# A change to a kernel

A Trainium2 kernel in Tile for eight cores. Each change is traced through the code before it is run; then its result is given, and at the end why.

## The inputs

From the reference program:

~~~python
kernel_name = 'mk_prb_d2_jaxref_r8_5742ad'
~~~

The reference program's inputs, by name, type and shape, before any split over the cores:

~~~text
L0_attn_X: bfloat16 [2, 1024, 512]
L0_attn_Wq: bfloat16 [512, 512]
L0_attn_Wk: bfloat16 [512, 128]
L0_attn_Wv: bfloat16 [512, 128]
L0_attn_Wo: bfloat16 [512, 512]
L0_ffn_W: bfloat16 [512, 512]
L0_ffn_bias: bfloat16 [512]
L0_ffn_A: bfloat16 [16, 16, 512]
L0_ffn_Bf: bfloat16 [16, 512, 16]
L0_ffn_coeffs: bfloat16 [16]
L0_ffn_scales: bfloat16 [16]
L1_attn_bv_q: bfloat16 [4, 128]
L1_attn_bv_k: bfloat16 [4, 128]
L1_attn_bv_v: bfloat16 [4, 128]
L1_ffn_router_w: bfloat16 [512, 16]
L1_ffn_router_b: bfloat16 [16]
L1_ffn_router_bias: bfloat16 [16]
L1_ffn_ew1: bfloat16 [16, 512, 128]
L1_ffn_eb1: bfloat16 [16, 128]
L1_ffn_ew2: bfloat16 [16, 512, 128]
L1_ffn_eb2: bfloat16 [16, 128]
L1_ffn_ew3: bfloat16 [16, 128, 512]
L1_ffn_eb3: bfloat16 [16, 512]
L1_ffn_sw1: bfloat16 [512, 256]
L1_ffn_sb1: bfloat16 [256]
L1_ffn_sw2: bfloat16 [512, 256]
L1_ffn_sb2: bfloat16 [256]
L1_ffn_sw3: bfloat16 [256, 512]
L1_ffn_sb3: bfloat16 [512]
~~~

## The kernel

This version passes the check below. Parts that the changes do not touch are left out, as marked.

~~~python
from contextlib import ExitStack
import ml_dtypes
import numpy as np
import concourse.bass as bass
from concourse import mybir
F32 = mybir.dt.float32
BF16 = mybir.dt.bfloat16
I32 = mybir.dt.int32
ALU = mybir.AluOpType
ACTF = mybir.ActivationFunctionType
AX = mybir.AxisListType
GROUPS = [list(range(8))]
NEG = -1.0e30
SHIFT = 300.0
def input_shard_spec():
    eight = ("core_a", "core_b", "hbm")
    return {"L0_ffn_W": (eight, None), "L0_ffn_Bf": (None, eight, None)}
def _tables():
    j = np.arange(64)
    inv = 1.0 / 10000.0 ** (np.arange(8, dtype=np.float32) / 8)
    rope = np.zeros((8, 2, 128, 32), np.float32)
    small = np.zeros((8, 2, 128, 16), np.float32)
# ... lines 23 to 25 left out
    for r in range(8):
        for g in range(2):
# ... lines 28 to 34 left out
            key = np.tile(np.arange(8), 2)
# ... lines 36 to 64 left out
def kernel(tc, ins, outs):
# ... lines 66 to 70 left out
    ET = mybir.EngineType
    with ExitStack() as ctx:
        cst = ctx.enter_context(tc.tile_pool(name="cst", bufs=1))
        wk = ctx.enter_context(tc.tile_pool(name="wk", bufs=2))
        pp = ctx.enter_context(tc.tile_pool(name="pp", bufs=5))
        psS = ctx.enter_context(tc.tile_pool(name="psS", bufs=2, space=bass.MemoryType.PSUM))
        psM = ctx.enter_context(tc.tile_pool(name="psM", bufs=2, space=bass.MemoryType.PSUM))
        psO = ctx.enter_context(tc.tile_pool(name="psO", bufs=1, space=bass.MemoryType.PSUM))
        psY = ctx.enter_context(tc.tile_pool(name="psY", bufs=1, space=bass.MemoryType.PSUM))
        ctx.enter_context(tc.manual_schedule(engines={ET.PE, ET.DVE, ET.Activation, ET.SP, ET.Pool}))
        pid = nc.sync.partition_id()
        def sb(shape, dt, name, tag=None, bufs=1):
            return cst.tile(shape, dt, name=name, tag=tag or name, bufs=bufs)
        early = tc.tile_pool(name="early", bufs=1)
        ea = early.__enter__()
        late = []
        def eb(shape, dt, name, tag=None, bufs=1):
            return ea.tile(shape, dt, name=name, tag=tag or name, bufs=bufs)
        def lb(shape, dt, name, tag=None, bufs=1):
            if not late:
                early.__exit__(None, None, None)
                late.append(ctx.enter_context(tc.tile_pool(name="late", bufs=1, reuse_waits="tile")))
            return late[0].tile(shape, dt, name=name, tag=tag or name, bufs=bufs)
        def mtile(shape, dt):
            return psM.tile(shape, dt, name="m", tag="m")
        heavy = []
        def load(out_ap, in_ap, depth=None):
            ins_ = sp.dma_start(out=out_ap, in_=in_ap)
            if depth:
                if len(heavy) >= depth:
                    tc.add_manual_dep(
                        ins_.ins, heavy[-depth].ins.name,
                        mybir.DependencyInfo(mybir.DependencyClass.Sync, mybir.DependencyReason.DATA), reason="queue depth")
                heavy.append(ins_)
            return ins_
# ... lines 106 to 113 left out
        def load_x(g):
            for b in range(2):
                sp.dma_start(
                    out=xq[g][64 * b : 64 * b + 64, :], in_=xr[bass.ds(pid, 1), b, 64 * g : 64 * g + 64, :].rearrange("o i d -> (o i) d"))
# ... lines 118 to 138 left out
        def clear_kq(g):
            dve.memset(ks[g][:], 0.0)
            dve.memset(ks[g][:, :, 16:18], 1.0)
            dve.memset(qs[g][:], 0.0)
        def clear_v(g, eng):
            eng.memset(vp[g][:], 0.0)
            eng.memset(vp[g][:, :, :, :, 16:17], 1.0)
# ... lines 146 to 149 left out
        def warm(n):
            wp = psS.tile([128, 2, 512], F32, name="S", tag="S")
            for i in range(n):
                pe.matmul(wp[:, i % 2, :], wz[:, 0:128], wz[:], start=True, stop=True, skip_group_check=True)
        def dm(n, place="Y"):
            wp = (psY if place == "Y" else psO).tile([128, 512], F32, name="dm", tag=place)
            for i in range(n):
                pe.matmul(wp[:], *((wo[:, 1, 0:128], wo[:, 0, :]) if L else (wz[:, 0:128], wz[:])), start=True, stop=True, skip_group_check=True)
        L = {}
# ... lines 159 to 183 left out
        def ln_bn(x_ap, name):
            st = wk.tile([128, 6], F32, name=name + "_st")
            dve.bn_stats(out=st[:], in_=x_ap)
            return st
        def ln_rs(st, name):
            mv = wk.tile([128, 2], F32, name=name + "_mv")
            dve.bn_aggr(out=mv[:], in_=st[:])
            ve = wk.tile([128, 1], F32, name=name + "_ve")
            dve.tensor_scalar(out=ve[:], in0=mv[:, 1:2], scalar1=1e-5, scalar2=None, op0=ALU.add)
            rs = wk.tile([128, 1], F32, name=name + "_rs")
            pool.tensor_tensor(out=rs[:], in0=ve[:], in1=nhalf[:], op=ALU.pow)
            return mv, rs
        def ln_stats(x_ap, name):
            return ln_rs(ln_bn(x_ap, name), name)
        def ln_apply(x_ap, out_ap, mv, rs):
            dve.tensor_scalar(out=out_ap, in0=x_ap, scalar1=mv[:, 0:1], scalar2=rs[:], op0=ALU.subtract, op1=ALU.mult)
        def xn_transpose(g):
            tp = mtile([128, 4, 128], BF16)
            xv = xn[g][:].rearrange("p (c k) -> p k c", k=4)
            for c in range(4):
                pe.transpose(tp[:, c, :], xv[:, c, :], ident[:])
            act.copy(out=xnT[g][:], in_=tp[:])
        def do_rope(src, n, g, outs4, name, hold=None):
            cosA = rope[:, 32 * g : 32 * g + 16]
            sinA = rope[:, 32 * g + 16 : 32 * g + 32]
            t1 = ea.tile([128, n, 16], F32, name=name + "_t1", tag="rt1", bufs=2)
            t2 = ea.tile([128, n, 16], F32, name=name + "_t2", tag="rt2", bufs=2)
# ... lines 211 to 213 left out
            dve.tensor_tensor(out=t2[:, :, 8:16], in0=s3[:, :, 0:8], in1=sinA[:, 8:16].unsqueeze(1).to_broadcast([128, n, 8]), op=ALU.mult)
            if hold is not None:
                hold.append(lambda: outs4(t1, t2))
                return
            outs4(t1, t2)
        def kv_proj(g):
            kv = mtile([128, 2, 128], F32)
            for n in range(2):
                for c in range(4):
                    pe.matmul(kv[:, n, :], xnT[g][:, c, :], wkv[:, n, c, :], start=(c == 0), stop=(c == 3))
            return kv
        def k_rope(g, kv):
            def fin(t1, t2):
                dve.tensor_tensor(out=ks[g][:, :, 0:16], in0=t1[:], in1=t2[:], op=ALU.add)
            do_rope(kv[:, 0, :], 8, g, fin, "rk")
            act.copy(out=vown[g][:], in_=kv[:, 1, :])
        def k_transpose(g):
            tp = mtile([128, 2, 128], BF16)
            for h in range(2):
                pe.transpose(tp[:, h, :], ks[g][:, 4 * h : 4 * h + 4, :].rearrange("p k d -> p (k d)"), ident[:])
            act.copy(out=kown[g][:], in_=tp[:])
        def kv_gather(g):
            with tc.collective(replica_groups=GROUPS, shared_outs=[kg[g][:], vg[g][:]], sems=2) as cc:
                i1 = cc.remote_dma_broadcast_einops(
                    kg[g][:].rearrange("p r h i -> p r (h i)"), kown[g][:].rearrange("p h i -> p (h i)"),
                    remote_sem=cc.sems[0], repeat="R p f -> S p R f")
                i2 = cc.remote_dma_broadcast_einops(
                    vg[g][:], vown[g][:], remote_sem=cc.sems[1], repeat="R (k r) f -> S (R r) k f", sizes={"r": 16})
                cc.wait_inc(cc.sems[0], i1, acquire=[kg[g][:]])
                cc.wait_inc(cc.sems[1], i2, acquire=[vg[g][:]])
        def k_unpack(g, b, hs=(0, 1)):
            for h in hs:
                dve.tensor_copy(
                    out=kr[g][:, b, h].rearrange("p k r i -> p r k i"),
                    in_=kg[g][:, :, h, 64 * b : 64 * b + 64].rearrange("p r (k i) -> p r k i", k=4))
        def v_unpack(g):
            dve.tensor_copy(
                out=vp[g][:, :, :, :, 0:16].rearrange("p b k h d -> p (b k) h d"),
                in_=vg[g][:].rearrange("p k (h d) -> p k h d", d=16))
        def q_transpose(g, dst, h, eng):
            tp = mtile([128, 4, 128], BF16)
            for gg in range(4):
                pe.transpose(tp[:, gg, :], qs[g][:, h, gg, :, :].rearrange("p s d -> p (s d)"), ident[:])
            if eng is act:
                act.copy(out=dst[:, h], in_=tp[:])
            else:
                dve.tensor_copy(out=dst[:, h], in_=tp[:])
        def q_proj(g):
            qp = (psO, psY)[g].tile([128, 512], F32, name="qp", tag="OY"[g])
            for c in range(4):
                pe.matmul(qp[:], xnT[g][:, c, :], wq[:, c, :], start=(c == 0), stop=(c == 3))
            return qp
        def q_rope(g, qp, hold=None):
            def fin(t1, t2):
                for h in range(2):
                    o4 = qs[g][:, h, :, :, 0:16].rearrange("p g s d -> p s g d")
                    a4 = t1[:, 16 * h : 16 * h + 16, :].rearrange("p (s g) d -> p s g d", s=4)
                    b4 = t2[:, 16 * h : 16 * h + 16, :].rearrange("p (s g) d -> p s g d", s=4)
                    dve.tensor_tensor(out=o4, in0=a4, in1=b4, op=ALU.add)
            do_rope(qp[:], 32, g, fin, "rq", hold)
        def first_keys():
            for s in range(4):
                rows = slice(32 * s, 32 * s + 32)
                dve.tensor_copy(
                    out=kz[rows, :, s, :].rearrange("p h (b r) -> p h b r", b=2),
                    in_=kg[0][rows, :, :, :].rearrange("p r h (b i) -> p h b r i", b=2)[:, :, :, :, 0])
        def shift_scores(g):
            S = mtile([128, 8, 64], F32)
            pe.matmul(
                S[:].rearrange("p a (s k) -> p (a s) k", s=4), ident[:],
                maskb[:, 16 * g : 16 * g + 16].unsqueeze(1).to_broadcast([128, 32, 16]),
                start=True, stop=False, skip_group_check=True)
            for hg in range(8):
                pe.matmul(
                    S[:, hg, :], qT0[g][:, hg // 4, hg % 4, :], kz[:, hg // 4].rearrange("p s k -> p (s k)"),
                    start=False, stop=True, skip_group_check=True)
            return S
        def shift_write(g, h, S):
            hs = slice(4 * h, 4 * h + 4)
            dve.tensor_reduce(
                out=cmax[g][:, hs], in_=S[:, hs].rearrange("p a (s k) -> p a s k", s=4), axis=AX.X, op=ALU.max)
            dve.tensor_scalar(
                out=qs[g][:, h, :, :, 16], in0=cmax[g][:, hs], scalar1=SHIFT, scalar2=-1.0, op0=ALU.add, op1=ALU.mult)
# ... lines 297 to 313 left out
        def ffn_a():
            wps = mtile([128, 2], F32)
            for c in range(2):
                pe.matmul(wps[:, c : c + 1], er[:, c * 128 : (c + 1) * 128], cwf[:], start=True, stop=True)
            dve.tensor_copy(out=wer[:], in_=wps[:])
        def ffn_b():
            tpb = mtile([128, 2, 64], BF16)
            for c in range(2):
                pe.transpose(tpb[:, c, :], bfs[:, 8 * c : 8 * c + 8, :].rearrange("o e r -> o (e r)"), ident[0:64, 0:64])
            for c in range(2):
                dve.tensor_scalar(out=bft[:, c, :], in0=tpb[:, c, :], scalar1=wer[:, c : c + 1], scalar2=None, op0=ALU.mult)
# ... lines 325 to 343 left out
        def ffn_x(g, half):
            fp = mtile([128, 256], F32)
            cs = slice(256 * half, 256 * half + 256)
            for c in range(4):
                pe.matmul(fp[:].rearrange("p (r o) -> p r o", r=4), xnT[g][:, c, :], wfg[:, 4 * half : 4 * half + 4, c, :], start=(c == 0), stop=(c == 3))
            dve.tensor_tensor(out=xF[g][:, cs], in0=fp[:], in1=xF[g][:, cs], op=ALU.add)
# ... lines 350 to 393 left out
        D = 4
# ... lines 395 to 419 left out
        for ep in range(8):
# ... lines 421 to 424 left out
        for n, (o, i) in enumerate(big):
            load(o, i, D)
            if n >= 3 and small:
                load(*small.pop(0))
        al = eb([128, 3, 4], F32, "al")
# ... lines 430 to 434 left out
        def bind_0():
            dve.scalar_tensor_tensor(
                out=ab[:], in0=bvT[:].rearrange("p n h -> p (n h)"), scalar=-1.0, in1=bvT[:].rearrange("p n h -> p (n h)"), op0=ALU.mult, op1=ALU.max)
        def bind_a():
            ap_ = mtile([128, 12], F32)
            pe.matmul(ap_[:], onesq[:], ab[:], start=True, stop=True)
            dve.tensor_copy(out=al[:].rearrange("p n h -> p (n h)"), in_=ap_[:])
            sg = eb([128, 2, 4], F32, "sg")
            dve.tensor_scalar(out=sg[:], in0=bvT[:, 0:2, :], scalar1=0.0, scalar2=2.0, op0=ALU.is_ge, op1=ALU.mult)
            dve.tensor_scalar(out=sg[:], in0=sg[:], scalar1=-1.0, scalar2=None, op0=ALU.add)
            qk2 = eb([128, 4], F32, "qk2")
            cst_scale = float(128.0**-0.5 * 4.0 * 0.5 / (128.0 * 128.0))
            dve.tensor_tensor(out=qk[:], in0=sg[:, 0, :], in1=sg[:, 1, :], op=ALU.mult)
            dve.tensor_tensor(out=qk2[:], in0=al[:, 0, :], in1=al[:, 1, :], op=ALU.mult)
            dve.scalar_tensor_tensor(out=qk[:], in0=qk[:], scalar=cst_scale, in1=qk2[:], op0=ALU.mult, op1=ALU.mult)
        def bind_b():
            sgv = eb([128, 512], F32, "sgv")
            dve.tensor_scalar(out=sgv[:], in0=bvB[:], scalar1=0.0, scalar2=2.0, op0=ALU.is_ge, op1=ALU.mult)
            alv = eb([128, 4], F32, "alv")
            dve.tensor_scalar(out=alv[:], in0=al[:, 2, :], scalar1=0.5 / 128.0, scalar2=None, op0=ALU.mult)
            dve.scalar_tensor_tensor(
                out=vbB[:], in0=sgv[:].rearrange("p (h d) -> p h d", h=4), scalar=-1.0,
                in1=alv[:].unsqueeze(2).to_broadcast([128, 4, 128]), op0=ALU.add, op1=ALU.mult)
# ... lines 458 to 463 left out
        def q0w(G, k):
            q0 = 16 * (k - 4 * G) if k >= 4 * G else 0
            return q0, 64 - q0
        def offsets(u):
            offs = [0]
            for b, h, k in u["items"]:
                offs.append(offs[-1] + 4 * q0w(u["G"], k)[1])
            return offs
        def unit_s(u):
            G, sp2 = u["G"], u["sp2"]
            offs = offsets(u)
            S = psS.tile([128, 2, 512], F32, name="S", tag="S")
# ... lines 476 to 485 left out
            P = pp.tile([128, 2, 512], BF16, name=tag, tag=tag, bufs=2 if u["shared"] else 5)
# ... lines 487 to 489 left out
            while n < len(u["items"]):
                b, h, k = u["items"][n]
                m = n + 1
                if k >= 4 * G:
                    q0, w = q0w(G, k)
                    while m < len(u["items"]) and u["items"][m][2] == k:
                        m += 1
                    v = P[:, :, offs[n] : offs[m]].rearrange("p s (g w) -> p s g w", w=w)[:, :, :, 0:16]
                    Pl[id(u)] = dve.tensor_tensor(out=v, in0=v, in1=mD.unsqueeze(1).unsqueeze(1).to_broadcast([128, 2, 4 * (m - n), 16]), op=ALU.min)
                n = m
        def pair_pv(pair, bsel, last=False):
            G = pair[0]["G"]
            offs = offsets(pair[0])
            O = Ot[(G, bsel)]
            first = True
            for n, (b, h, k) in enumerate(pair[0]["items"]):
# ... lines 506 to 508 left out
                for u in pair:
                    P = Pt[id(u)]
                    for s2 in range(2):
                        s = 2 * u["sp2"] + s2
                        m = pe.matmul(
                            O[32 * s : 32 * s + 32, h, :, q0:64], vp[k // 4][:, b, k % 4, 4 * h + s, :],
                            P[:, s2, offs[n] : offs[n + 1]].rearrange("p (g w) -> p g w", g=4),
                            start=(h == 0 and k == 0), stop=last, skip_group_check=True)
                        if first:
                            tc.add_manual_dep(
# ... lines 519 to 521 left out
        def o_copy(G, b):
            if G not in oT:
                oT[G] = sb([128, 2, 4, 2, 64], BF16, f"oT{G}")
            dve.tensor_copy(out=oT[G][:, :, :, b, :], in_=Ot[(G, b)][:])
        def norm_steps(G):
            hold = {}
            def ntile(shape, dt):
                if G == 0:
                    return mtile(shape, dt)
                return psS.tile(shape, dt, name="Sn", tag="S")
            def a():
# ... lines 533 to 537 left out
                rd = wk.tile([128, 8, 4], F32, name="rd", bufs=1)
                dve.reciprocal(out=rd[:], in_=t5[:, :, :, 16])
                On = wk.tile([128, 512], BF16, name="On", bufs=1)
# ... lines 541 to 545 left out
                cl = wk.tile([128, 8, 4], F32, name="cl", bufs=1)
                dve.tensor_scalar(out=cl[:], in0=rd[:], scalar1=1e-30, scalar2=1e34, op0=ALU.max, op1=ALU.min)
                hold["rd"], hold["cl"] = rd, cl
            def t():
                onT = wk.tile([128, 4, 128], BF16, name="onT", bufs=1)
                tq = ntile([128, 4, 128], BF16)
                for c in range(4):
                    pe.transpose(tq[:, c, :], hold["On"][:, c * 128 : (c + 1) * 128], ident[:])
                dve.tensor_copy(out=onT[:], in_=tq[:])
                hold["t"] = onT
            def okay():
                rd, cl = hold["rd"], hold["cl"]
                dve.tensor_tensor(out=cl[:], in0=cl[:], in1=rd[:], op=ALU.is_equal)
                okp = wk.tile([128, 1], F32, name="okp", bufs=1)
                dve.tensor_reduce(out=okp[:], in_=cl[:].rearrange("p a b -> p (a b)"), axis=AX.X, op=ALU.min)
                hold["okp"] = okp
            def true_max():
                mx = [wk.tile([128, 8, 4], F32, name=nm, bufs=1) for nm in ("rd", "cl")]
                zp = pp.tile([128, 2, 4, 4, 32], BF16, name="tmz", tag="P4", bufs=2)
                for hg in range(8):
                    h, gg = hg // 4, hg % 4
                    for s in range(4):
                        rows = slice(32 * s, 32 * s + 32)
                        for kgp in range(G + 1):
                            M = mtile([128, 512], F32)
# ... lines 571 to 588 left out
                for b in range(2):
                    O = psO.tile([128, 2, 4, 64], F32, name="tmO", tag="O")
                    for h in range(2):
                        for k in range(4 * G + 4):
                            q0, w = q0w(G, k)
                            for s in range(4):
                                rows = slice(32 * s, 32 * s + 32)
                                S = mtile([128, 512], F32)
                                pe.matmul(
                                    S[:, 0 : 4 * w].rearrange("p (g w) -> p g w", g=4), kr[k // 4][rows, b, h, k % 4].rearrange("p r i -> p (r i)"),
                                    qT[G][rows, h, :, 64 * b + q0 : 64 * b + 64], start=True, stop=True, skip_group_check=True)
                                P = zp[:, flip % 2].rearrange("p g s d -> p (g s d)")
                                flip += 1
                                act.activation(out=P[:, 0 : 4 * w], in_=S[:, 0 : 4 * w], func=ACTF.Exp, scale=0.25)
                                if k >= 4 * G:
                                    v = P[:, 0 : 4 * w].rearrange("p (g w) -> p g w", w=w)[:, :, 0:16]
                                    dve.tensor_tensor(out=v, in0=v, in1=mD.unsqueeze(1).to_broadcast([128, 4, 16]), op=ALU.min)
                                pe.matmul(
                                    O[rows, h, :, q0:64], vp[k // 4][:, b, k % 4, 4 * h + s, :], P[:, 0 : 4 * w].rearrange("p (g w) -> p g w", g=4),
                                    start=(h == 0 and k == 0), stop=(h == 1 and k == 4 * G + 3), skip_group_check=True)
                    dve.tensor_copy(out=oT[G][:, :, :, b, :], in_=O[:])
            def pm(half):
                cs = slice(256 * half, 256 * half + 256)
                if G == 0:
                    hold["px", half] = mtile([128, 256], F32)[:]
                else:
                    hold["px", half] = ntile([128, 256], F32)[:]
                for c in range(4):
                    pe.matmul(hold["px", half], hold["t"][:, c, :], wo[:, c, cs], start=(c == 0), stop=(c == 3))
            def pa(half):
                cs = slice(256 * half, 256 * half + 256)
                if half == 0:
                    hold["st"] = wk.tile([128, 2, 6], F32, name="ln1_st")
                dve.tensor_tensor(out=x1[G][:, cs], in0=hold["px", half], in1=xF[G][:, cs], op=ALU.add)
                dve.bn_stats(out=hold["st"][:, half, :], in_=x1[G][:, cs])
            return dict(a=a, t=t, ok=okay, tm=true_max, p0=lambda: (pm(0), pa(0)), p1=lambda: (pm(1), pa(1)),
                        pq=lambda: (pm(0), pm(1), pa(0), pa(1)), hold=hold)
        k1r, v1g, p1h = {}, {}, []
        okall = sb([128, 2, 8], BF16, "okall")
        def layer1_steps(G):
            hd = {}
            if G == 0:
                p1h.append(lb([128, 8, 2, 4, 64], BF16, "p1"))
            p1 = p1h[0]
            def ln():
                hd["st"] = ln_rs(L[G]["hold"]["st"], "ln1")
            def ap():
                xn1 = wk.tile([128, 512], BF16, name="xn1")
                ln_apply(x1[G][:], xn1[:], *hd["st"])
                hd["xn1"] = xn1
            def trp():
                x1P = lb([128, 4, 128], BF16, f"x1P_{G}")
                tp = mtile([128, 4, 128], BF16)
                xv = hd["xn1"][:].rearrange("p (c k) -> p k c", k=4)
                for c in range(4):
                    pe.transpose(tp[:, c, :], xv[:, c, :], ident[:])
                dve.tensor_copy(out=x1P[:], in_=tp[:])
                hd["x1P"] = x1P
            def tr():
                xn1 = hd["xn1"]
                x1F = lb([128, 514], BF16, f"x1T_{G}")
                pool.tensor_copy(out=x1F[:, 512:514], in_=L[G]["hold"]["okp"][:].to_broadcast([128, 2]))
                x1T = x1F[:, 0:512].rearrange("p (h i) -> p h i", h=4)
                tp = mtile([128, 4, 128], BF16)
                for c in range(4):
                    pe.transpose(tp[:, c, :], xn1[:, c * 128 : (c + 1) * 128], ident[:])
                act.copy(out=x1T, in_=tp[:])
                v1 = lb([128, 512], BF16, f"v1_{G}")
                dve.tensor_tensor(out=v1[:], in0=xn1[:], in1=vbB[:].rearrange("p h d -> p (h d)"), op=ALU.mult)
                hd["v1"] = v1
                hd["x1T"] = x1T
                k1F = lb([128, 8, 514], BF16, f"k1g_{G}", "kA", 1)
                k1g = k1F[:, :, 0:512].rearrange("p r (h i) -> p r h i", h=4)
                hd["k1F"] = k1F
                v1g[G] = lb([128, 8, 512], BF16, f"v1g_{G}")
                hd["k1g"] = k1g
                v1 = hd["v1"]
                with tc.collective(replica_groups=GROUPS, shared_outs=[k1F[:], v1g[G][:]], sems=2) as cc:
                    i1 = cc.remote_dma_broadcast_einops(
                        k1F[:], x1F[:],
                        remote_sem=cc.sems[0], repeat="R p f -> S p R f")
                    i2 = cc.remote_dma_broadcast_einops(
                        v1g[G][:], v1[:], remote_sem=cc.sems[1], repeat="R (k r) f -> S (R r) k f", sizes={"r": 16})
                    cc.wait_inc(cc.sems[0], i1, acquire=[k1F[:]])
                    cc.wait_inc(cc.sems[1], i2, acquire=[v1g[G][:]])
            def q1_scale():
                q1T = lb([128, 4, 128], BF16, f"q1T_{G}")
                hd["q1T"] = q1T
                for h in range(4):
                    dve.tensor_scalar(out=q1T[:, h, :], in0=hd["x1T"][:, h, :], scalar1=qk[:, h : h + 1], scalar2=None, op0=ALU.mult)
            def unpack(h, eng):
                if h == 0:
                    k1r[G] = lb([128, 4, 2, 4, 8, 16], BF16, f"k1r_{G}")
                k1g = hd["k1g"]
                if h == 0:
                    pool.tensor_copy(out=okall[:, G, :], in_=hd["k1F"][:, :, 512])
                for b in range(2):
                    o = k1r[G][:, h, b].rearrange("p k r i -> p r k i")
                    i = k1g[:, :, h, 64 * b : 64 * b + 64].rearrange("p r (k i) -> p r k i", k=4)
                    if eng is act:
                        act.copy(out=o, in_=i)
                    else:
                        eng.tensor_copy(out=o, in_=i)
            def router_a():
                lg = mtile([128, 16], F32)
                for c in range(4):
                    pe.matmul(lg[:], hd["x1P"][:, c, :], rw[:, c, :], start=(c == 0), stop=False)
                pe.matmul(lg[:], ident[:], rbB[:, 0, :], start=False, stop=True)
                mx = wk.tile([128, 1], F32, name="mx")
                dve.tensor_reduce(out=mx[:], in_=lg[:], axis=AX.X, op=ALU.max, negate=True)
                ex = wk.tile([128, 16], F32, name="ex")
                sm = wk.tile([128, 1], F32, name="sm")
                act.activation(out=ex[:], in_=lg[:], func=ACTF.Exp, bias=mx[:], accum_out=sm[:])
                hd["ex"], hd["sm"] = ex, sm
            def router_b():
                rs = wk.tile([128, 1], F32, name="rsm")
                dve.reciprocal(out=rs[:], in_=hd["sm"][:])
                sc = wk.tile([128, 16], F32, name="sc")
                dve.scalar_tensor_tensor(out=sc[:], in0=hd["ex"][:], scalar=rs[:], in1=rbB[:, 1, :], op0=ALU.mult, op1=ALU.add)
                dve.tensor_reduce(out=gm[G][:, 0:4], in_=sc[:].rearrange("p (g e) -> p g e", g=4), axis=AX.X, op=ALU.max)
                g8 = wk.tile([128, 8], F32, name="g8")
                dve.max(out=g8[:], in_=gm[G][:])
                pen = wk.tile([128, 4], F32, name="pen")
                dve.tensor_scalar(out=pen[:], in0=gm[G][:, 0:4], scalar1=g8[:, 1:2], scalar2=NEG, op0=ALU.is_lt, op1=ALU.mult)
                mk = wk.tile([128, 16], F32, name="mk")
                dve.tensor_tensor(
                    out=mk[:].rearrange("p (g e) -> p g e", g=4), in0=sc[:].rearrange("p (g e) -> p g e", g=4),
                    in1=pen[:].unsqueeze(2).to_broadcast([128, 4, 4]), op=ALU.add)
                e8 = wk.tile([128, 8], F32, name="e8")
                dve.max(out=e8[:], in_=mk[:])
                sel = wk.tile([128, 16], BF16, name="sel")
                dve.tensor_scalar(out=sel[:], in0=mk[:], scalar1=e8[:, 1:2], scalar2=None, op0=ALU.is_ge)
                dve.scalar_tensor_tensor(out=gt[G][:, 0:16], in0=mk[:], scalar=e8[:, 1:2], in1=sc[:], op0=ALU.is_ge, op1=ALU.mult)
                hd["sel"] = sel
                g32 = wk.tile([128, 16], F32, name="g32")
                dve.tensor_scalar(out=g32[:], in0=gt[G][:, 0:16], scalar1=0.5, scalar2=None, op0=ALU.mult)
                hd["g32"] = g32
            def slots_a():
                cp = mtile([1, 16], F32)
                pe.matmul(cp[:], ones[:], hd["sel"][:], start=True, stop=True)
                key = sb([1, 16], F32, f"key{G}")
                dve.scalar_tensor_tensor(out=key[:], in0=cp[:], scalar=0.5, in1=iota[:], op0=ALU.is_gt, op1=ALU.mult)
                v8 = wk.tile([1, 8], F32, name="v8")
                dve.max(out=v8[:], in_=key[:])
                ix = sb([1, 8], mybir.dt.uint32, f"ix{G}")
                dve.max_index(out=ix[:], in_max=v8[:], in_values=key[:])
                hd["ix"], hd["key"], hd["v8"] = ix, key, v8
                hd["e"] = {}
            def slots_b():
                more = sb([1, 1], I32, f"more{G}")
                dve.tensor_scalar(out=more[:], in0=hd["v8"][0:1, 7:8], scalar1=0.5, scalar2=None, op0=ALU.is_gt)
                hd["more"] = more
            def load_slots(base):
                ix = hd["ix"] if base == 0 else hd["ix2"]
                _, vals = nc.values_load_multi_w_load_instructions(
                    ix[0:1, :], engines=[ET.PE, ET.DVE] if base == 0 else [ET.PE], min_val=0, max_val=15,
                    skip_runtime_bounds_check_because="position found by max_index in a row of 16")
                hd["e"][base] = list(vals)
            def gates(base):
                es = hd["e"][base]
                gp = mtile([128, 8], F32)
                for j in range(8):
                    pe.matmul(gp[:, j : j + 1], idhalf[:], gt[G][:, bass.ds(es[j], 1)], start=(j == 0), stop=True, skip_group_check=True)
                gs = wk.tile([128, 8], F32, name="gs", tag=f"gs{base}", bufs=1)
                dve.tensor_copy(out=gs[:], in_=gp[:])
                hd[("gs", base)] = gs
            def yinit():
                tg = mtile([32, 128], BF16)
                pe.transpose(tg[:], gt[G][:], ident[:])
                gT = wk.tile([32, 128], BF16, name="gT")
                dve.tensor_copy(out=gT[:], in_=tg[:])
                hd["gT"] = gT
            def yinit2(halves=(0, 1)):
                yw = 512 // len(hd["Y"])
                for j, Y in enumerate(hd["Y"]):
                    if j not in halves:
                        continue
                    pe.matmul(Y[:], hd["gT"][:], b3[:, j * yw : j * yw + yw], start=False, stop=False, skip_group_check=True)
            def moe_p(base, ep, e):
                if e == 0:
                    if G == 1 and (base is None or (base == 0 and ep % 2)):
                        p = psS.tile([128, 2, 512], F32, name="S", tag="S")[:, 0, :].rearrange("p (n e i) -> p n e i", e=2, n=2)
                    else:
                        p = mtile([128, 2, 2, 128], F32)[:]
                    hd[("p", base, ep)] = p
                    for j in range(2):
                        if base is None:
                            pe.matmul(p[:, j], ones1[:], btile[:, 16:18, j, :], start=(j == 0), stop=False, skip_group_check=True)
                        else:
                            bt = btile[:, bass.ds(hd["e"][base][2 * ep + j], 1), :, :].rearrange("p o n i -> p (o n) i")
                            pe.matmul(p[:, :, j, :], ones1[:], bt, start=(j == 0), stop=False, skip_group_check=True)
                p = hd[("p", base, ep)]
                if base is None:
                    for c in (0, 1) if e == 0 else (2, 3):
                        pe.matmul(
                            p.rearrange("p n e i -> p n (e i)"), hd["x1P"][:, c, :], sw12[:, :, c, :], start=False, stop=(c == 3), skip_group_check=True)
                else:
                    for c in range(4):
                        rt = w12[:, bass.ds(hd["e"][base][2 * ep + e], 1), :, c, :].rearrange("p o n i -> p (o n) i")
                        pe.matmul(p[:, :, e, :], hd["x1P"][:, c, :], rt, start=False, stop=(c == 3), skip_group_check=True)
            def moe_t(base, ep):
                th = wk.tile([128, 2, 128], BF16, name="th", tag=f"moth{base or 0}", bufs=1 if base == 8 else 2)
                act.activation(out=th[:], in_=hd[("p", base, ep)][:, 0], func=ACTF.Tanh, scale=0.5)
                hd[("th", base, ep)] = th
            def moe_u(base, ep):
                p, th = hd[("p", base, ep)], hd[("th", base, ep)]
                u = wk.tile([128, 2, 128], BF16, name="u", tag=f"mou{base or 0}", bufs=1 if base == 8 else 2)
                dve.scalar_tensor_tensor(out=u[:], in0=th[:], scalar=1.0, in1=p[:, 0], op0=ALU.add, op1=ALU.mult)
                hd[("u", base, ep)] = u
            def moe_w(base, ep):
                p, u = hd[("p", base, ep)], hd[("u", base, ep)]
                v = wk.tile([128, 2, 128], BF16, name="v", tag=f"mov{base or 0}", bufs=1 if base == 8 else 3)
                if base is None:
                    dve.tensor_tensor(out=v[:], in0=u[:], in1=p[:, 1], op=ALU.mult)
                else:
                    for e in range(2):
                        g = 2 * ep + e
                        gate = hd["g32"][:, bass.ds(hd["e"][0][g], 1)] if base == 0 else hd[("gs", base)][:, g : g + 1]
                        dve.scalar_tensor_tensor(
                            out=v[:, e, :], in0=p[:, 1, e, :], scalar=gate, in1=u[:, e, :], op0=ALU.mult, op1=ALU.mult)
                hd[("v", base, ep)] = v
            def moe_v(base, ep):
                moe_u(base, ep)
                moe_w(base, ep)
            def moe_h(base, ep, eng):
                tp = mtile([128, 2, 128], BF16)
                for e in range(2):
                    pe.transpose(tp[:, e, :], hd[("v", base, ep)][:, e, :], ident[:])
                hT = wk.tile([128, 2, 128], BF16, name="hT", tag=f"mohT{base or 0}", bufs=1 if base == 8 else 4)
                if eng is act:
                    act.copy(out=hT[:], in_=tp[:])
                else:
                    dve.tensor_copy(out=hT[:], in_=tp[:])
                hd[("h", base, ep)] = hT
            def moe_b(base, ep, halves=(0, 1)):
                hT = hd[("h", base, ep)]
                if base is None:
                    if G == 0:
                        hd["Y"] = [psY.tile([128, 512], F32, name="Y", tag="Y")]
                    else:
                        hd["Y"] = [psO.tile([128, 256], F32, name="Y", tag="O"), psY.tile([128, 256], F32, name="Y", tag="Y")]
                for e in range(2):
                    rt = sw3[:, e, :] if base is None else w3[:, bass.ds(hd["e"][base][2 * ep + e], 1), :].rearrange("p o i -> p (o i)")
                    yw = 512 // len(hd["Y"])
                    for j, Y in enumerate(hd["Y"]):
                        if j not in halves:
                            continue
                        pe.matmul(Y[:], hT[:, e, :], rt[:, j * yw : j * yw + yw], start=(base is None and e == 0), stop=False, skip_group_check=True)
            def more_slots():
                rv = nc.values_load(
                    hd["more"][0:1, 0:1], engines=[ET.PE, ET.Activation, ET.DVE], min_val=0, max_val=1,
                    skip_runtime_bounds_check_because="result of a comparison")
                with tc.If(rv > 0):
                    kn = sb([1, 16], F32, f"kn{G}")
                    dve.tensor_scalar(out=kn[:], in0=hd["key"][:], scalar1=-1.0, scalar2=None, op0=ALU.mult)
                    v8b = sb([1, 8], F32, f"v8b{G}")
                    dve.max(out=v8b[:], in_=kn[:])
                    ix2 = sb([1, 8], mybir.dt.uint32, f"ix2_{G}")
                    dve.max_index(out=ix2[:], in_max=v8b[:], in_values=kn[:])
                    hd["ix2"] = ix2
                    load_slots(8)
                    gates(8)
                    moe_p(8, 0, 0)
                    moe_p(8, 0, 1)
                    moe_t(8, 0)
                    moe_v(8, 0)
                    for ep in range(1, 4):
                        moe_p(8, ep, 0)
                        moe_p(8, ep, 1)
                        moe_h(8, ep - 1, dve)
                        moe_t(8, ep)
                        moe_v(8, ep)
                        moe_b(8, ep - 1)
                    moe_h(8, 3, dve)
                    moe_b(8, 3)
            items = [(b, k) for k in range(4 * G + 4) for b in range(2)]
            units1, cur, used = [], [], 0
            for b, k in items:
                w = q0w(G, k)[1]
                bank = used // 512
                if used % 512 + 4 * w > 512:
                    used = (bank + 1) * 512
                if used + 4 * w > 1024:
                    units1.append(cur)
                    cur, used = [], 0
                cur.append((b, k, used // 512, used % 512))
                used += 4 * w
            units1.append(cur)
            def at_s(u):
                S = psS.tile([128, 2, 512], F32, name="S", tag="S")
                for b, k, bank, off in u:
                    q0, w = q0w(G, k)
                    for h in range(4):
                        pe.matmul(
                            S[:, bank, off + h * w : off + (h + 1) * w], k1r[k // 4][:, h, b, k % 4, :, :].rearrange("p r i -> p (r i)"),
                            hd["q1T"][:, h, 64 * b + q0 : 64 * b + 64], start=True, stop=True, skip_group_check=True)
                T = pp.tile([128, 2, 512], BF16, name="P", tag="P")
                hd[("T", id(u))] = T
                for bank in range(2):
                    wmax = max([off + 4 * q0w(G, k)[1] for b, k, bk, off in u if bk == bank], default=0)
                    if wmax == 512 and bank == 0 and max([off + 4 * q0w(G, k)[1] for b, k, bk, off in u if bk == 1], default=0) == 512:
                        act.activation(out=T[:], in_=S[:], func=ACTF.Tanh)
                        break
                    if wmax:
                        act.activation(out=T[:, bank, 0:wmax], in_=S[:, bank, 0:wmax], func=ACTF.Tanh)
            def at_d(u, eng=dve):
                T = hd[("T", id(u))]
                n = 0
                while n < len(u):
                    b, k, bank, off = u[n]
                    q0, w = q0w(G, k)
                    if w == 64 and k < 4 * G:
                        m = n
                        while m < len(u) and u[m][1] < 4 * G:
                            m += 1
                        if (m - n) % 2 == 0 and b == 0:
                            eng.tensor_scalar(
                                out=p1[:, k : k + (m - n) // 2].rearrange("p k b h q -> p (k b h q)"),
                                in0=T[:].rearrange("p a q -> p (a q)")[:, 512 * bank + off : 512 * bank + off + 256 * (m - n)],
                                scalar1=1.0, scalar2=None, op0=ALU.add)
                            n = m
                            continue
                    m = n + 1
                    if m < len(u) and u[m][1] == k and u[m][2] == bank:
                        m += 1
                    src = T[:, bank, off : off + 4 * w * (m - n)].rearrange("p (h w) -> p h w", w=w)
                    dst = p1[:, k, b : b + m - n].rearrange("p b h q -> p (b h) q")
                    if k < 4 * G:
                        eng.tensor_scalar(out=dst, in0=src, scalar1=1.0, scalar2=None, op0=ALU.add)
                    elif eng is pool:
                        eng.tensor_scalar(out=dst[:, :, q0:64], in0=src, scalar1=1.0, scalar2=None, op0=ALU.add)
                        dd = dst[:, :, q0 : q0 + 16]
                        eng.tensor_tensor(out=dd, in0=dd, in1=m01.unsqueeze(1).to_broadcast([128, 4 * (m - n), 16]), op=ALU.mult)
                    else:
                        eng.scalar_tensor_tensor(
                            out=dst[:, :, q0 : q0 + 16], in0=src[:, :, 0:16], scalar=1.0,
                            in1=m01.unsqueeze(1).to_broadcast([128, 4 * (m - n), 16]), op0=ALU.add, op1=ALU.mult)
                        if w > 16:
                            eng.tensor_scalar(out=dst[:, :, q0 + 16 : 64], in0=src[:, :, 16:w], scalar1=1.0, scalar2=None, op0=ALU.add)
                    n = m
            def fin_h(half):
                cs = slice(256 * half, 256 * half + 256)
                yo = lb([128, 256], BF16, f"yoh_{half}")
                dve.tensor_tensor(out=yo[:], in0=hd["Y"][half][:], in1=x1[G][:, cs], op=ALU.add)
                fgh = lb([128, 8, 256], BF16, f"fgh_{half}")
                with tc.collective(replica_groups=GROUPS, shared_outs=[fgh[:]], sems=1) as cc:
                    i1 = cc.remote_dma_broadcast_einops(fgh[:], yo[:], remote_sem=cc.sems[0], repeat="R p f -> S p R f")
                    cc.wait_inc(cc.sems[0], i1, acquire=[fgh[:]])
                for b, eng in enumerate((sp, act if half else sp)):
                    eng.dma_start(
                        out=out[b, 512 * G : 512 * G + 512, cs].rearrange("(i r) d -> i r d", r=8), in_=fgh[64 * b : 64 * b + 64, :, :])
            def at_pv(u, heads=range(4)):
                for h in heads:
                    for b, k, bank, off in u:
                        pe.matmul(
                            hd["Y"][h * 128 // (512 // len(hd["Y"]))][64 * b : 64 * b + 64, h * 128 % (512 // len(hd["Y"])) : h * 128 % (512 // len(hd["Y"])) + 128], p1[:, k, b, h, :],
                            v1g[k // 4][:, 4 * b + k % 4, h * 128 : (h + 1) * 128], start=False, stop=False, skip_group_check=True)
            def zero_p1():
                for kk in range(1, 4):
                    pool.memset(p1[:, kk + 4 * G, :, :, 0 : 16 * kk], 0.0)
            def fin_y():
                yo = lb([128, 512], BF16, f"yo_{G}")
                hd["yo"] = yo
                dve.tensor_tensor(out=yo[:], in0=hd["Y"][0][:], in1=x1[G][:], op=ALU.add)
            def fin_g():
                yo = hd["yo"]
                fg = lb([128, 8, 512], BF16, f"fg_{G}", "fg", 1)
                with tc.collective(replica_groups=GROUPS, shared_outs=[fg[:]], sems=1) as cc:
                    i1 = cc.remote_dma_broadcast_einops(fg[:], yo[:], remote_sem=cc.sems[0], repeat="R p f -> S p R f")
                    cc.wait_inc(cc.sems[0], i1, acquire=[fg[:]])
                for b in range(2):
                    sp.dma_start(
                        out=out[b, 512 * G : 512 * G + 512, :].rearrange("(i r) d -> i r d", r=8),
                        in_=fg[64 * b : 64 * b + 64, :, :])
            d = dict(ln=ln, ap=ap, tp=trp, tr=tr, rt=router_a, rb=router_b, zp=zero_p1, sl=slots_a, sn=slots_b, yi=yinit, y2=yinit2,
                     ld=lambda: load_slots(0), sb=lambda: moe_b(None, 0),
                     q1=q1_scale, more=more_slots, fy=fin_y, fg=fin_g)
            for h in range(4):
                for nm, eng in (("A", act), ("D", dve), ("P", pool)):
                    d[f"k{h}{nm}"] = lambda h=h, eng=eng: unpack(h, eng)
            for nm, base, eps in (("s", None, (0,)), ("m", 0, range(4))):
                for ep in eps:
                    key = "S" if base is None else f"m{ep}"
                    d[key + "x"] = lambda base=base, ep=ep: moe_p(base, ep, 0)
                    d[key + "y"] = lambda base=base, ep=ep: (moe_p(base, ep, 1), moe_t(base, ep))
                    d[key + "v"] = lambda base=base, ep=ep: moe_v(base, ep)
                    d[key + "h"] = lambda base=base, ep=ep: moe_h(base, ep, dve if G == 0 and ep == 0 else act)
                    d[key + "u"] = lambda base=base, ep=ep: moe_u(base, ep)
                    d[key + "w"] = lambda base=base, ep=ep: moe_w(base, ep)
                    if base is not None:
                        d[key + "b"] = lambda ep=ep: moe_b(0, ep)
                        d[key + "l"] = lambda ep=ep: moe_b(0, ep, (0,))
                        d[key + "r"] = lambda ep=ep: moe_b(0, ep, (1,))
            for i, u in enumerate(units1):
                d[f"s{i}"] = lambda u=u: at_s(u)
                d[f"d{i}"] = lambda u=u: at_d(u)
                d[f"d{i}P"] = lambda u=u: at_d(u, pool)
                d[f"v{i}"] = lambda u=u: at_pv(u)
                d[f"v{i}l"] = lambda u=u: at_pv(u, (0, 1))
                d[f"v{i}r"] = lambda u=u: at_pv(u, (2, 3))
            d["y2l"] = lambda: yinit2((0,))
            d["y2r"] = lambda: yinit2((1,))
            d["f0"] = lambda: fin_h(0)
            d["f1"] = lambda: fin_h(1)
            d["n"] = len(units1)
            return d
        def unit(G, sp2, items, shared=False):
            return dict(G=G, sp2=sp2, items=items, shared=shared)
        plan = []
        for G in range(2):
            packs = [(0, 1, 3)] if G == 0 else [(0, 1), (2, 3), (4, 5, 7)]
            us = {b: [[unit(G, sp2, [(b, h, k) for k in pk]) for sp2 in range(2)] for h in range(2) for pk in packs] for b in range(2)}
            sh = [unit(G, sp2, [(b, h, 2 if G == 0 else 6) for b in range(2) for h in range(2)], True) for sp2 in range(2)]
            seq = [(pr, 0, None) for pr in us[0]] + [(sh, 0, "o0")] + [(pr, 1, None) for pr in us[1]]
            seq[-1] = (seq[-1][0], 1, sh)
            plan += seq
        def steps(G, names):
            for nm in names.split():
                if nm == "p0" and G == 0 and "ln" not in L[0]:
                    L[0].update(layer1_steps(0))
                    dve.tensor_scalar(out=sw3[:], in0=sw3[:], scalar1=0.5, scalar2=None, op0=ALU.mult)
                L[G][nm]()
        def open_layer(G):
            L[G] = dict(norm_steps(G), **layer1_steps(G))
        sh1 = []
        sh1 = []
        sh1 = []
        lo = [
            lambda: (dm(1, "O"), q_transpose(1, qT0[1], 0, dve)),
            lambda: (q_transpose(1, qT0[1], 1, dve), dm(1)),
            lambda: (ffn_a(), sh1.append(shift_scores(1))),
            lambda: (shift_write(1, 0, sh1[0]), shift_write(1, 1, sh1[0]), dm(2)),
            lambda: (ffn_b(), bind_0(), dm(2)),
            lambda: (q_transpose(1, qT[1], 0, act), dm(1)),
            lambda: (q_transpose(1, qT[1], 1, dve), ffn_c(0)),
            lambda: (ffn_c(1), k_unpack(1, 0), dm(1)),
            lambda: (dm(2), k_unpack(1, 1)),
            lambda: (dm(1), v_unpack(1)),
        ]
        hi = ["bind", "a", "X00", "t", "X01 ok", "p0", "p1 ln", "X10", "X11 ap", "dm1", "tp", "tr", "rt zp dm1", "Sx", "Sy dm1", "rb dm1", "Sv dm2", "sl k0P k1P k2P k3P dm1", "sn yi dm1", "ld Sh m0x",
              "m0y sb y2", "m0v m1x", "m0h m1y q1", "m1v m0b m2x", "m2y m1h s0 s1", "m1b"]
        def slot(n):
            if n < len(lo):
                if lo[n]:
                    lo[n]()
                return
            n -= len(lo)
            if n == 0:
                ab_now()
            if n < len(hi):
                steps(0, hi[n])
        def ab_now():
            L[0] = dict(norm_steps(0))
            sp.dma_start(out=wz[:], in_=causal_t[bass.ds(pid, 1), :, :].rearrange("o p f -> (o p) f"))
            for g in range(2):
                for half in range(2):
                    L[0][f"X{g}{half}"] = lambda g=g, half=half: ffn_x(g, half)
            L[0]["bind0"] = bind_0
            L[0]["bind"] = lambda: (bind_a(), bind_b())
            L[0]["dm1"] = lambda: dm(1)
            L[0]["dm2"] = lambda: dm(2)
        def pv_of(entry):
            pair, b, extra = entry
            G = pair[0]["G"]
            if (G, b) not in Ot:
                Ot[(G, b)] = psO.tile([128, 2, 4, 64], F32, name="O", tag="O")
            pair_pv(pair, b, last=extra is not None)
            if extra == "o0":
                o_copy(G, 0)
            elif extra is not None:
                pair_pv(extra, 1, last=True)
                o_copy(G, 1)
        k = 0
        for n in range(len(plan) + 1):
            if n == 1:
                dm(4, "O")
            if n < len(plan):
                unit_s(plan[n][0][0])
            if n:
                slot(k)
                k += 1
            if n < len(plan):
                unit_s(plan[n][0][1])
            if n:
                pv_of(plan[n - 1])
                slot(k)
                k += 1
        open_layer(1)
        while k < len(lo) + len(hi):
            slot(k)
            k += 1
        def verdict():
            fp = mtile([1, 16], F32)
            pe.matmul(fp[:], ones[:], okall[:].rearrange("p a b -> p (a b)"), start=True, stop=True)
            bs = sb([1, 1], F32, "bs")
            dve.tensor_reduce(out=bs[:], in_=fp[:], axis=AX.X, op=ALU.min)
            bad = sb([1, 1], I32, "bad")
            dve.tensor_scalar(out=bad[:], in0=bs[:], scalar1=127.5, scalar2=None, op0=ALU.is_lt)
            return bad
        steps(0, "m2v")
        steps(1, "a")
        steps(0, "m3x")
        steps(1, "t")
        steps(0, "m3y d0P")
        steps(1, "pq ln ok")
        steps(0, "m2h m2b v0 m3u d1P")
        dm(2, "O")
        steps(1, "ap")
        steps(0, "m3w")
        steps(1, "tp tr rt")
        steps(0, "more")
        steps(0, "m3h")
        steps(1, "zp rb Sx Sy sl")
        steps(0, "m3b v1")
        steps(1, "sn ld Sv m0x Sh m0y")
        steps(0, "fy")
        steps(1, "k0P k1P k2P k3P")
        steps(0, "fg")
        steps(1, "sb q1 yi m0v m1x m1y m0h more s0 m1v d0 m2x m2y m1h s1 m2v d1 m0l m1l s2 m3x m3y m2h d2 m3v s3 y2l m2l v0l v1l d3")
        bad = verdict()
        steps(1, "m3h v2l m0r m3l v3l f0 m1r m2r m3r y2r v0r v1r v2r v3r f1")
        def redo():
            for G in range(2):
                steps(G, "tm")
            moes = " ".join(f"m{ep}{c}" for ep in range(4) for c in "xyvhb")
            for G in range(2):
                open_layer(G)
                att = " ".join(f"{c}{i}" for i in range(L[G]["n"]) for c in "sdv")
                steps(G, f"a ok t p0 p1 ln ap tp tr rt zp rb Sx Sy Sv Sh sl sn ld sb yi y2 {moes} q1 k0P k1P k2P k3P {att} more")
                steps(G, "fy fg" if G == 0 else "f0 f1")
        rv = nc.values_load(
            bad[0:1, 0:1], min_val=0, max_val=1, skip_runtime_bounds_check_because="result of a comparison")
        with tc.If(rv > 0):
            redo()
~~~

## The check

Each version is built for the chip and then run in the instruction-level simulator with its race detector on. The run must end, and the outputs must be finite and agree with the reference within bounds. A version can fail by a data race, a semaphore race, a deadlock, NaN or inf, wrong values, a read of memory that it has not written, or a refusal by the build. The simulator fills memory that was never written with NaN and refuses most reads of bytes that still belong to an earlier tile. Tile gives a tile its slot at its first write; tiles of one tag take their slots in the order in which the code first writes them, while other ready work may be reordered; a deadlock over slots is found when the kernel is built.

## Change 1, to the kernel above

~~~diff
--- before.py
+++ after.py
@@ -766,7 +766,7 @@
                     pe.matmul(Y[:], hd["gT"][:], b3[:, j * yw : j * yw + yw], start=False, stop=False, skip_group_check=True)
             def moe_p(base, ep, e):
                 if e == 0:
-                    if G == 1 and (base is None or (base == 0 and ep % 2)):
+                    if (G == 1 and (base is None or (base == 0 and ep % 2))) or (G == 0 and base == 0 and ep == 3):
                         p = psS.tile([128, 2, 512], F32, name="S", tag="S")[:, 0, :].rearrange("p (n e i) -> p n e i", e=2, n=2)
                     else:
                         p = mtile([128, 2, 2, 128], F32)[:]
@@ -1026,7 +1026,7 @@
             lambda: (dm(1), v_unpack(1)),
         ]
         hi = ["bind", "a", "X00", "t", "X01 ok", "p0", "p1 ln", "X10", "X11 ap", "dm1", "tp", "tr", "rt zp dm1", "Sx", "Sy dm1", "rb dm1", "Sv dm2", "sl k0P k1P k2P k3P dm1", "sn yi dm1", "ld Sh m0x",
-              "m0y sb y2", "m0v m1x", "m0h m1y q1", "m1v m0b m2x", "m2y m1h s0 s1", "m1b"]
+              "m0y sb y2", "m0v m1x", "m0h m1y q1", "m1v m0b dm1", "m1h s0 s1", "m1b"]
         def slot(n):
             if n < len(lo):
                 if lo[n]:
@@ -1085,22 +1085,21 @@
             bad = sb([1, 1], I32, "bad")
             dve.tensor_scalar(out=bad[:], in0=bs[:], scalar1=127.5, scalar2=None, op0=ALU.is_lt)
             return bad
-        steps(0, "m2v")
         steps(1, "a")
-        steps(0, "m3x")
+        steps(0, "m2x")
         steps(1, "t")
-        steps(0, "m3y d0P")
+        steps(0, "m2y d0P")
         steps(1, "pq ln ok")
-        steps(0, "m2h m2b v0 m3u d1P")
-        dm(2, "O")
+        steps(0, "m2u v0 m3x d1P")
         steps(1, "ap")
-        steps(0, "m3w")
+        steps(0, "m2w")
         steps(1, "tp tr rt")
-        steps(0, "more")
-        steps(0, "m3h")
+        steps(0, "more m2h m3y")
         steps(1, "zp rb Sx Sy sl")
-        steps(0, "m3b v1")
-        steps(1, "sn ld Sv m0x Sh m0y")
+        steps(0, "m2b v1")
+        steps(1, "sn ld Sv m0x")
+        steps(0, "m3v m3h m3b")
+        steps(1, "Sh m0y")
         steps(0, "fy")
         steps(1, "k0P k1P k2P k3P")
         steps(0, "fg")
~~~

### Trace

1. The diff, hunk by hunk.
   - Hunk 1, `moe_p`: G=0, base 0, ep 3 now takes `p` from `psS` tag "S" (bufs=2, two banks per tile) instead of `psM` tag "m".
   - Hunk 2, `hi`: "m1v m0b m2x" becomes "m1v m0b dm1", and "m2y m1h s0 s1" becomes "m1h s0 s1". This removes a `psM` tile and adds `dm(1)`, a tile of `psY` tag "Y" (bufs=1).
   - Hunk 3, the tail: m2x/m2y move after G=1 "a" and "t"; m2v is split into m2u and m2w; m3x moves after v0; m3y follows `more`; m3v, m3h and m3b move after G=1's "sn ld Sv m0x". `dm(2, "O")` goes. Tags touched: moth0, mou0, mov0, mohT0, "m", "S", "Y", "O", and the slot-index registers.

2. PSUM budget. `psS` is 2 slots of [128, 2, 512] F32, 4 KiB each, so 4 banks. `psM` has 2, `psO` 1, `psY` 1. The total is 8 banks, and no pool or shape grows. A `p` slice [:, 0, :] is 512 F32, one whole bank. Its rearrange "p (n e i) -> p n e i" with e=2, n=2 gives i=128, the shape the `psM` branch has. Space and shape are settled.

3. Does G=0's m3 `p` starve `psS`? Users of tag "S" in code order after s0 and s1 are G=1 "t" (`ntile`), "pq" (two tiles), m3x, G=1 Sx, then G=1 m1x. The tiles inside "a" are in left-out lines. The two "pq" tiles are read by pa(0) and pa(1) before m3x, so they can release. m3x holds one slot until `m3v`; Sx takes the other until Sv. m1x comes after both Sv and m3v. Two live tiles at most fit in two slots.

4. Does the accumulation in that bank survive the split? m3x issues the bias matmul with `start=(j == 0)`, then j=1 with start False, then four matmuls for e=0; m3y adds e=1 later. By the Trainium skill's PSUM page, a first matmul clears the bits of its own 2 KiB bank only. What runs between (tp, tr, rt, the `If` body, m2h) writes `psM` or `psY` banks. The partial sum stays.

5. `psM` with m2 moved: m2x takes one slot and m2w, its last reader, precedes "tp tr rt". Between them "t" and "pq" use `ntile`, which for G=1 is `psS`, and v0 writes Y. During `more`, `gates(8)`, `moe_p(8)` and `moe_h(8)` therefore have both slots. G=1 m0x then holds one slot while m3h and Sh take the other in turn. This closes.

6. SBUF ring tags, taken in first-write order.
   - moth0 (2): S, m0, m1, m2, m3, G1 S, G1 m0. G1 m0 needs one free slot: Sv and m3v, the readers of G1 S's and m3's tiles, are both written before "Sh m0y".
   - mov0 (3): S, m0, m1, m2, G1 S, m3, G1 m0. G1 m0 reuses m2's slot; m2h has read it.
   - mohT0 (4): S, m0, m1, m2, m3, G1 S. m3 reuses S's slot, read by `sb`; G1 S reuses m0's, read by m0b.
   - mou0 (2): S, m0, m1, m2, G1 S, m3. m3 reuses m2's slot, read by m2w.
   None of these blocks.

7. Registers: m3v and m3b use `hd["e"][0]` of G=0 after G=1's "ld". Each G has its own `hd`, and `list(vals)` holds separate values. The printed code also interleaves `load_slots(8)` with later uses of `hd["e"][0]`. How the builder assigns registers is not printed, so nothing is concluded beyond the separate names.

8. Now the added "dm1" in `hi`. Its binding is `L[0]["dm1"] = lambda: dm(1)`, and `dm(n, place="Y")` writes `wp = (psY if place == "Y" else psO).tile([128, 512], F32, name="dm", tag=place)`. So the tile is tag "Y" of `psY`, whose pool is `bufs=1`. Its operands are `wo`, since `L` is not empty; they are legal. Question: is the one slot free at that point?

9. Walking `hi` from its later items: "sn yi dm1", "ld Sh m0x", "m0y sb y2", "m0v m1x", "m0h m1y q1", "m1v m0b dm1", "m1h s0 s1", "m1b". `sb` is `moe_b(None, 0)`, which for G=0 runs `hd["Y"] = [psY.tile([128, 512], F32, name="Y", tag="Y")]` and writes it at once with start True. The slot belongs to G=0's accumulator from there. Every dm1 or dm2 of the passing `hi` lies before `sb`; the new one lies three items after it.

10. When does that accumulator let go? Its accessors after `sb` are y2, m0b, then m1b (last item of `hi`), v0, the `more` body, m2b, v1, m3b, and finally `fin_y`, which reads `hd["Y"][0][:]`. The slot is released only when all of these have finished.

11. Can the wait be met? The dm matmul is a first write to a new tag "Y" tile, so it must wait for that release. It is on PE. `tc.manual_schedule` names PE, and m1b, v0, m2b, v1 and m3b are PE instructions issued after it. They stand behind the dm matmul; the dm matmul waits for the Y tile's release; the release needs those matmuls and then DVE's `fin_y`. This is a cycle. Reordering could not dissolve it either. Moving the dm matmul after `fin_y` would need PE to leave its written order.

12. Could it instead come out as a clobbered accumulator? That would need the slot to be handed out while later accessors remain. The release depends on every accessor, so the allocator finds no slot rather than sharing one. The removed `dm(2, "O")` was on tag "O", after the last G=1 attention copy, and carried no wait that others needed.

13. Weighing: the moved m2/m3 steps and the `psS` tile close on slots, accumulation and ring tags. The one fault is the new dm1 on the single "Y" slot, between `sb` and `fin_y`. It holds on every schedule and needs no input data. The forecast is a deadlock over slots, found when the kernel is built.

Verdict before the run: it deadlocks (chance of passing: 4 in 100).

### Result

The version deadlocked.

~~~text
concourse.bass_interp.DeadlockException: Deadlock detected!
Tile dm_1375 (needed by I-1376, InstMatmult from kernel.py::157) is waiting for a slot of tag 'Y' of pool 'psY' (bufs=1); all of that tag's slots are held by Y_1289.
If the tiles on a line above must be live at the same time, raise bufs= for their tag or give some of them another tag.
Core 0, ins I-1378, InstMatmult from kernel.py::816 deadlocked waiting for instruction I-1376, InstMatmult from kernel.py::157 to start in instruction I-1378
Core 0, ins I-1379, InstMatmult from kernel.py::816 deadlocked waiting for instruction I-1378, InstMatmult from kernel.py::816 to start in instruction I-1379
Core 0, ins I-1381, InstTensorCopy from kernel.py::819 deadlocked waiting for instruction I-1378, InstMatmult from kernel.py::816 to complete in instruction I-1381
Core 0, ins I-1381, InstTensorCopy from kernel.py::819 deadlocked waiting for instruction I-1379, InstMatmult from kernel.py::816 to complete in instruction I-1381
Core 0, ins I-1383, InstMatmult from kernel.py::882 deadlocked waiting for instruction I-1379, InstMatmult from kernel.py::816 to start in instruction I-1383
Core 0, ins I-1384, InstMatmult from kernel.py::882 deadlocked waiting for instruction I-1383, InstMatmult from kernel.py::882 to start in instruction I-1384
Core 0, ins I-1385, InstMatmult from kernel.py::882 deadlocked waiting for instruction I-1383, InstMatmult from kernel.py::882 to start in instruction I-1385
Core 0, ins I-1386, InstMatmult from kernel.py::882 deadlocked waiting for instruction I-1383, InstMatmult from /opt
~~~

## Trying a fix

Steps 8 to 11 found this fault. `dm_1375`, needed by matmul I-1376 from line 157, is the tile of the new `dm1` in `hi`; `Y_1289`, the only holder of tag 'Y' (bufs=1), is the accumulator written by `sb`. The repair drops that filler.

~~~diff
--- before.py
+++ after.py
@@ -1027,5 +1027,5 @@
         ]
         hi = ["bind", "a", "X00", "t", "X01 ok", "p0", "p1 ln", "X10", "X11 ap", "dm1", "tp", "tr", "rt zp dm1", "Sx", "Sy dm1", "rb dm1", "Sv dm2", "sl k0P k1P k2P k3P dm1", "sn yi dm1", "ld Sh m0x",
-              "m0y sb y2", "m0v m1x", "m0h m1y q1", "m1v m0b dm1", "m1h s0 s1", "m1b"]
+              "m0y sb y2", "m0v m1x", "m0h m1y q1", "m1v m0b", "m1h s0 s1", "m1b"]
         def slot(n):
             if n < len(lo):
~~~

No tag 'Y' tile is now written between `sb` and `fin_y`, and `dm1` yields no value that is read. The moved m2 and m3 steps remain: at most two live tiles in `psS` and in `psM`, and closed rings for `moth0`, `mou0`, `mov0` and `mohT0`. The risks are slot-index registers of G=0 and G=1 live together after the second `ld`, and the left-out lines of `a`. Both look small, so a pass is likely. Chance of passing: 86 in 100.

The patched version passed the check.

The pass confirms that dropping the filler cures the slot fault, on a version that was not run on a chip. "No tag 'Y' tile is now written" should read no other tile: `y2` and `m0b` still write the accumulator. The patch gives up one filler matmul; the moves of m2 and m3 stay. The result does not show whether the arms in `more_slots` and `redo` were taken. No other printed filler stands between `sb` and `fin_y`.

## Why change 1 failed

The rule is in the check's statement: a tile takes its slot at its first write, tiles of one tag are first written in code order, and a deadlock over slots is found when the kernel is built. A slot is not handed on while its tile still has accessors to come.

Before the change, each `dm1` and `dm2` entry in `hi` came before `sb`, so none asked for tag "Y" while G=0's accumulator held it.

On a chip. The build stops while the instructions are being ordered, so no program exists and nothing reaches a chip.

The trace in hindsight. The forecast was right, by the real cause: steps 8 to 11 decided it, and they hold. The PSUM total of 8 banks and the ring orders of step 6 recount correctly.

Step 3 could not see the tiles of G=1 "a", which are left out, and step 7 left register assignment open. The failing run settles neither. The patched version keeps the `psS` tile for m3 and the moved m2 and m3 steps, so its pass closes both for the check. Step 12's claim that the slot is withheld rather than shared is borne out by the message.

To carry over. When a filler matmul is added to a step list, find its tile's tag and pool, and check that no tile holding the slot it needs still has a write or read to come that stands behind the filler on its engine, or that waits, on any engine, for something that stands there.
